# A change to a kernel

A Trainium2 kernel in Tile for eight cores. Each change is traced through the code before it is run; then its result is given, and at the end why.

## The inputs

From the reference program:

~~~python
kernel_name = 'mk_seq_postln_d1_jaxref_r4_ee6250'
~~~

The reference program's inputs, by name, type and shape, before any split over the cores:

~~~text
L0_attn_hidden: bfloat16 [16, 512, 256]
L0_attn_Wk: bfloat16 [64, 256]
L0_attn_Wv: bfloat16 [64, 256]
L0_attn_Wq: bfloat16 [64, 256]
L0_attn_Wo: bfloat16 [256, 64]
L0_attn_ckw: bfloat16 [64, 4]
L0_attn_ckb: bfloat16 [64]
L0_attn_cvw: bfloat16 [64, 4]
L0_attn_cvb: bfloat16 [64]
L0_attn_cqw: bfloat16 [64, 4]
L0_attn_cqb: bfloat16 [64]
L0_attn_mW1: bfloat16 [64, 64]
L0_attn_mW2: bfloat16 [64, 64]
L0_attn_aW: bfloat16 [64, 256]
L0_attn_ab: bfloat16 [64]
L0_attn_eW: bfloat16 [64, 256]
L0_attn_eb: bfloat16 [64]
L0_attn_tW: bfloat16 [64, 256]
L0_attn_tb: bfloat16 [64]
L0_attn_norm_g: bfloat16 [256]
L0_attn_gW: bfloat16 [256, 256]
L0_attn_gb: bfloat16 [256]
L0_ffn_gate_w: bfloat16 [8, 256]
L0_ffn_expert_w: bfloat16 [8, 256, 256]
~~~

## The kernel

This version passes the check below.

~~~python
import numpy as np
import ml_dtypes
from concourse import bass, mybir
BF = mybir.dt.bfloat16
F32 = mybir.dt.float32
U32 = mybir.dt.uint32
ACT = mybir.ActivationFunctionType
ALU = mybir.AluOpType
NB = 2
NC_ = 4
T = 128
N = NC_ * T
H = 256
D = 64
E = 8
def input_shard_spec():
    return {"L0_attn_hidden": (("core_a", "core_b", "hbm"), None, None)}
def _pack(parts):
    off, o = {}, 0
    for n, a in parts:
        off[n] = (o, o + a.shape[1])
        o += a.shape[1]
    return np.concatenate([a for _, a in parts], 1).astype(ml_dtypes.bfloat16), off
def _consts():
    iot = np.tile(np.arange(8, dtype=np.float32), (128, 1))
    return _pack([("ident", np.eye(128, dtype=np.float32)), ("iota", iot)])
KEYS = ("cf", "hq", "rt", "x1", "oh", "ot", "spt", "eta", "K", "q32", "AK", "h")
class Rec:
    FILL = 0.5
    ROUNDS = 8
    LAT = {"PE": 0.22, "DVE": 0.13, "ACT": 0.13, "POOL": 0.13, "SP": 0.0}
    def __init__(self, nc):
        self.nc = nc
        self.ops, self.meta = [], []
        self.hist = {}
        self.bank_pe = {}
        self.banks = []
        for n, e in (("vector", "DVE"), ("scalar", "ACT"), ("gpsimd", "POOL"), ("tensor", "PE"), ("sync", "SP")):
            setattr(self, n, _Eng(self, getattr(nc, n), e))
    @staticmethod
    def region(ap):
        t = ap.tensor
        es = 2 if ap.dtype == BF else 4
        a = list(ap.ap)
        row = a[0][0] if a[0][0] else 1 << 40
        p0 = ap.offset // row
        offs = [(ap.offset - p0 * row) * es]
        width = es
        dims = [(st * es, c) for st, c in a[1:] if c > 1 and st]
        if dims and dims[-1][0] == es:
            width = es * dims[-1][1]
            dims = dims[:-1]
        for st, c in dims:
            offs = [o + st * k for o in offs for k in range(c)]
        m = 0
        for o in offs:
            lo, hi = o // 4, -(-(o + width) // 4)
            m |= ((1 << (hi - lo)) - 1) << lo
        return t.name, (p0, p0 + a[0][1], m)
    def add(self, eng, fn, dur, reads, writes, lat=None, stop=None):
        i = len(self.ops)
        deps = set()
        for kind, lst in (("r", reads), ("w", writes)):
            for name, box in lst:
                for j, k, b in self.hist.get(name, ()):
                    if kind == "r" and k == "r":
                        continue
                    if b[0] < box[1] and box[0] < b[1] and b[2] & box[2]:
                        deps.add(j)
        for kind, lst in (("r", reads), ("w", writes)):
            for name, box in lst:
                h = self.hist.setdefault(name, [])
                if kind == "w":
                    h[:] = [e for e in h if not (box[0] <= e[2][0] and e[2][1] <= box[1] and not e[2][2] & ~box[2])]
                h.append((i, kind, box))
        if eng == "PE":
            for name, _ in writes:
                if name in self.bank_pe:
                    deps.add(self.bank_pe[name])
                self.bank_pe[name] = i
        deps.discard(i)
        self.banks.append(sorted({name for name, _ in reads + writes if name.startswith("ps") and name[2].isupper()}))
        self.meta.append((writes[0][0].split("_")[0] if writes else "", stop))
        self.ops.append((eng, fn, dur, deps, self.LAT[eng] if lat is None else lat))
        return i
    def issue(self):
        n = len(self.ops)
        succ = [[] for _ in range(n)]
        for i, o in enumerate(self.ops):
            for j in o[3]:
                succ[j].append(i)
        EDGE = {"DVE": {"DVE": 0.125, "ACT": 0.13, "POOL": 0.155, "PE": 0.15}, "ACT": {"ACT": 0.13, "DVE": 0.14, "POOL": 0.18, "PE": 0.17},
                "POOL": {"POOL": 0.123, "DVE": 0.07, "ACT": 0.07, "PE": 0.115}, "PE": {"PE": 0.0, "DVE": 0.2, "ACT": 0.2, "POOL": 0.2}}
        def edge(j, i):
            o = self.ops[j]
            if o[4] > 100.0:
                return 2.4 + o[4] / 350e3
            if o[4] >= 1.0:
                return o[4]
            return EDGE.get(o[0], {}).get(self.ops[i][0], 0.05)
        rank = [0.0] * n
        for i in reversed(range(n)):
            rank[i] = self.ops[i][2] + max((edge(i, k) + rank[k] for k in succ[i]), default=0.0)
        pred = [sorted(o[3]) for o in self.ops]
        def run(prio, fwd):
            nxt, prv = (succ, pred) if fwd else (pred, succ)
            left = [len(p) for p in prv]
            ready = [0.0] * n
            pend = {e: [] for e in self.LAT}
            free = {e: 0.0 for e in self.LAT}
            if fwd:
                free["POOL"] = 1.45
            dma = 0.0
            for i in range(n):
                if not left[i]:
                    pend[self.ops[i][0]].append(i)
            start = [0.0] * n
            cand = {}
            wr, rd = {}, {}
            def at(i):
                t = ready[i]
                for x in self.banks[i]:
                    if self.ops[i][0] == "PE":
                        t = max(t, rd.get(x, 0.0) + 0.17)
                    else:
                        t = max(t, wr.get(x, 0.0) + 0.2)
                return t
            for _ in range(n):
                best = None
                for e, lst in pend.items():
                    if not lst:
                        continue
                    if e not in cand:
                        when = {i: at(i) for i in lst}
                        t0 = max(free[e], min(when.values()))
                        i = max((i for i in lst if when[i] <= t0 + 1e-9), key=lambda i: prio[i])
                        for k in lst:
                            if prio[k] > prio[i] + 1.0 and when[k] < t0 + min(0.3, 0.6 * self.ops[i][2]):
                                i = k
                        cand[e] = (max(t0, when[i]), i, e)
                    if best is None or cand[e] < best:
                        best = cand[e]
                t, i, e = best
                pend[e].remove(i)
                cand.pop(e)
                start[i] = t
                free[e] = done = t + self.ops[i][2]
                if self.banks[i]:
                    cand.clear()
                    use = wr if e == "PE" else rd
                    for x in self.banks[i]:
                        use[x] = max(use.get(x, 0.0), done)
                lat = None
                if self.ops[i][4] > 100.0 and fwd:
                    dma = max(free[e] + 1.0, dma) + self.ops[i][4] / 350e3
                    done, lat = dma + 1.4, 0.0
                for k in nxt[i]:
                    g = lat if lat is not None else edge(i, k) if fwd else edge(k, i)
                    ready[k] = max(ready[k], done + g)
                    left[k] -= 1
                    if not left[k]:
                        pend[self.ops[k][0]].append(k)
                        cand.pop(self.ops[k][0], None)
            return start, max(start[i] + self.ops[i][2] for i in range(n))
        best, prio = None, rank
        for _ in range(self.ROUNDS):
            start, span = run(prio, True)
            if best is None or span < best[1]:
                best = (start, span)
            print("ROUND", span)
            back, bs = run([start[i] + self.ops[i][2] for i in range(n)], False)
            prio = [back[i] + self.ops[i][2] for i in range(n)]
        order = sorted((best[0][i], i, i) for i in range(n))
        import json
        print("PRED", best[1], {e: round(sum(o[2] for o in self.ops if o[0] == e), 1) for e in self.LAT}, "maxrank", max(rank))
        st = best[0]
        print("KEYS", "; ".join(f"{t + 8.75:.1f} {self.ops[i][0]} {self.meta[i][0]}" for t, _, i in order if self.meta[i][0] in KEYS))
        print("OPREC " + json.dumps([(round(t, 3), self.ops[i][0], self.meta[i][0], round(self.ops[i][2], 3), i, sorted(self.ops[i][3])) for t, _, i in order]))
        i = max(range(n), key=lambda i: rank[i])
        path = []
        while True:
            path.append(f"{self.ops[i][0]}:{self.meta[i][0]}@{st[i]:.1f}")
            if not succ[i]: break
            i = max(succ[i], key=lambda k: edge(i, k) + rank[k])
        print("RANKPATH", " ".join(path))
        i = max(range(n), key=lambda i: st[i] + self.ops[i][2]); path = []
        last = {}
        pe = {}
        for t, _, k in order:
            pe[k] = last.get(self.ops[k][0]); last[self.ops[k][0]] = k
        while i is not None:
            c = [(st[j] + self.ops[j][2] + edge(j, i), j, "") for j in pred[i]]
            if pe[i] is not None: c.append((st[pe[i]] + self.ops[pe[i]][2], pe[i], "*"))
            path.append(f"{self.ops[i][0]}:{self.meta[i][0]}@{st[i] + 8.75:.1f}")
            if not c: break
            m = max(c); path[-1] += m[2]; i = m[1]
        print("BLOCK", " ".join(path[::-1]))
        c0 = [(best[0][i] - 0.35, best[0][i] + self.ops[i][2] + 0.35) for i in range(n)
              if self.ops[i][0] != "PE" and any(x.startswith("psC0") for x in self.banks[i])]
        busy, open_ = 0.2, False
        for t, _, i in order:
            if self.ops[i][0] == "PE":
                if not open_ and not any(a < t and busy < b for a, b in c0):
                    for _ in range(min(16, int((t - busy) * self.FILL / 0.13))):
                        self.filler()
                if self.meta[i][0] == "psC0" and self.meta[i][1] is not None:
                    open_ = not self.meta[i][1]
                busy = t + self.ops[i][2]
            self.ops[i][1]()
class _Eng:
    def __init__(self, rec, eng, name):
        self.rec, self.eng, self.name = rec, eng, name
    def __getattr__(self, meth):
        f = getattr(self.eng, meth)
        def call(*args, **kw):
            isap = lambda v: hasattr(v, "tensor") and hasattr(v, "ap")
            aps = [("out" if k == 0 else "in", v) for k, v in enumerate(args) if isap(v)]
            if not isap(args[0] if args else None):
                aps = [("in", v) for _, v in aps]
            for k, v in kw.items():
                if isap(v):
                    aps.append(("out" if k in ("out", "accum_out") else "in", v))
            outs = [v for k, v in aps if k == "out"]
            inns = [v for k, v in aps if k == "in"]
            ptr = sum(v.shape[-1] == 1 and len(v.shape) == 2 for v in inns[1:])
            dur, lat = self.cost(meth, outs, inns, kw, ptr, args)
            rd = [self.rec.region(v) for v in inns if v.space != "DRAM"]
            wr = [self.rec.region(v) for v in outs if v.space != "DRAM"]
            if self.name == "ACT" and meth == "activation":
                fn = args[2] if len(args) > 2 else kw.get("func")
                if fn in (ACT.Silu, ACT.Tanh, ACT.Softplus):
                    rd.append(("acttable", (0, 1, 1)))
            if meth == "preload_act_table_set":
                wr.append(("acttable", (0, 1, 1)))
            return self.rec.add(self.name, lambda: f(*args, **kw), dur, rd, wr, lat, kw.get("stop"))
        return call
    def cost(self, meth, outs, inns, kw, ptr, args):
        e = self.name
        if meth == "preload_act_table_set":
            return 1.3, 0.0
        nel = lambda v: int(np.prod(v.shape[1:]))
        n = max([nel(v) for v in outs] + ([] if meth == "matmul" else [nel(v) for v in inns]))
        if meth == "dma_start":
            by = n * 2 * 128
            return (0.38 if e == "SP" else 0.52), by
        sb = all(v.space != "PSUM" for v in outs + inns)
        b2 = all(v.dtype == BF for v in outs + inns)
        acc = "accum_out" in kw
        if e == "PE":
            return max(n * 0.515e-3, 0.025), None
        if e == "ACT":
            return (0.052 if inns[0].space == "PSUM" else 0.094) + n * 0.83e-3 + 0.093 * (min(ptr, 1) + acc), None
        if e == "DVE":
            if meth == "tensor_tensor_scan":
                return 0.316, None
            if meth == "memset":
                return 0.01 + n * 0.53e-3, None
            if meth in ("tensor_tensor", "scalar_tensor_tensor"):
                fast = b2 and meth == "tensor_tensor"
                return 0.065 + n * (0.52e-3 if fast else 1.04e-3) + 0.065 * (acc or (ptr > 0 and meth != "tensor_tensor")), None
            r = (0.26e-3 if sb else 0.52e-3) if all(v.dtype == BF for v in outs + inns[:1]) else (0.52e-3 if sb else 1.04e-3)
            return 0.065 + n * r + 0.065 * ptr, None
        if meth == "memset":
            return 0.03 + n * 0.82e-3, None
        if ALU.pow in args:
            return 0.35 + 0.16 * n, None
        if meth == "tensor_copy":
            return 0.1 + n * 1.0e-3, None
        return 0.13 + n * 1.95e-3, None
def kernel(tc, ins, outs):
    nc = tc.nc
    w = {k.replace("L0_attn_", "").replace("L0_ffn_", ""): v for k, v in ins.items()}
    x = w["hidden"]
    out = outs[0]
    carr, coff = _consts()
    ctab = nc.inline_tensor(carr, name="ktab")
    R = Rec(nc)
    mm = R.tensor.matmul
    with (
        tc.sbuf_pool(name="const", bufs=1) as cp,
        tc.psum_pool(name="ps", bufs=1) as pp_,
        tc.manual_schedule(),
    ):
        PS = {n: pp_.tile([128, 512], F32, name="ps" + n) for n in ("C0", "C1", "S", "Q", "P0", "P1", "O", "Y")}
        rot = {}
        warm = cp.tile([128, 252], BF, name="warm")
        nc.vector.memset(warm[:], 0.5)
        R.filler = lambda: nc.tensor.matmul(PS["C0"][:, 260:512], lhsT=warm[:, 0:128], rhs=warm[:], start=True, stop=True)
        def ps(names, shape=(128, 512), dt=F32):
            k = rot[names] = rot.get(names, -1) + 1
            ap = PS[names[k % len(names)]][:]
            if dt == BF:
                ap = ap.bitcast(BF)
            n = int(np.prod(shape[1:]))
            ap = ap[:, 0:n]
            if len(shape) == 3:
                ap = ap.rearrange("p (a b) -> p a b", b=shape[2])
            return ap
        bufs = {}
        def sb(shape, dt, tag, n=2):
            lst, k = bufs.setdefault(tag, ([], [0]))
            if len(lst) < n:
                lst.append(cp.tile(list(shape), dt, name=f"{tag}_{len(lst)}"))
            k[0] += 1
            return lst[(k[0] - 1) % n]
        every = cp.tile([128, 3, 8, 2 * H], BF, name="every")
        every3 = cp.tile([128, 2, 8, H], BF, name="every3")
        ot = cp.tile([128, NC_, 2, H], BF, name="ot")
        cst = cp.tile([128, carr.shape[1]], BF, name="cst")
        built = {}
        def C(n):
            if n in built:
                return built[n]
            a, b = coff[n]
            return cst[:, a:b]
        def build(n, cols, fills):
            t = cp.tile([128, cols], BF, name="c_" + n)
            R.vector.memset(t[:], 0.0)
            for p0, p1, c0, c1, v in fills:
                R.vector.memset(t[p0:p1, c0:c1], v)
            built[n] = t[:]
        ident = C("ident")
        xt = cp.tile([128, NC_, NB, H], BF, name="xt")
        xr = x.rearrange("b (c p) h -> p c b h", p=T)
        wsm = cp.tile([128, 6, 128], BF, name="wsm")
        R.sync.dma_start(out=xt[:, 0], in_=xr[:, 0])
        R.scalar.preload_act_table_set("softplus")
        R.sync.dma_start(out=cst[:], in_=ctab[:, :])
        def wload(eng, i, n):
            eng.dma_start(out=wsm[:, i], in_=w[n].rearrange("d (a h) -> (d a) h", a=2))
        wload(R.sync, 3, "tW")
        wload(R.sync, 0, "Wk")
        for b in range(2):
            (R.sync, R.sync)[b].dma_start(out=xt[:, 1:4, b], in_=xr[:, 1:4, b])
        wload(R.sync, 4, "aW")
        wload(R.sync, 5, "eW")
        wload(R.sync, 1, "Wv")
        wload(R.sync, 2, "Wq")
        col = cp.tile([128, 16], BF, name="col")
        R.vector.memset(col[:], 0.0)
        colq = cp.tile([128, 8], BF, name="colq")
        R.vector.memset(colq[:], 0.0)
        aeb = cp.tile([128, 1], BF, name="aeb")
        mws = cp.tile([128, 2, 64], BF, name="mws")
        R.vector.memset(mws[:], 0.0)
        def small(dst, n, i):
            v = w[n]
            k = 4 if n.endswith("w") else 1
            R.gpsimd.dma_start(out=dst[0:64, i:i + k], in_=v[:, :] if k == 4 else v[:, None])
        small(col, "tb", 15)
        small(col, "ckw", 0)
        small(col, "ckb", 12)
        small(col, "cvw", 4)
        small(col, "cvb", 13)
        R.gpsimd.dma_start(out=aeb[0:64], in_=w["ab"][:, None])
        R.gpsimd.dma_start(out=aeb[64:128], in_=w["eb"][:, None])
        R.gpsimd.dma_start(out=mws[0:64, 0], in_=w["mW1"][:, :])
        R.gpsimd.dma_start(out=mws[0:64, 1], in_=w["mW2"][:, :])
        small(colq, "cqw", 0)
        small(colq, "cqb", 4)
        gwn = cp.tile([128, 2, H], BF, name="gwn")
        R.sync.dma_start(out=gwn[:], in_=w["gW"].rearrange("(a p) h -> p a h", p=128))
        wo = cp.tile([128, 2, D], BF, name="wo")
        R.sync.dma_start(out=wo[:], in_=w["Wo"].rearrange("(a p) d -> p a d", p=128))
        gtw = cp.tile([128, H], BF, name="gtw")
        R.vector.memset(gtw[:], 0.0)
        R.sync.dma_start(out=gtw[0:8], in_=w["gate_w"][:, :])
        gbr = cp.tile([128, H], BF, name="gbr")
        R.vector.memset(gbr[:], 0.0)
        ngc = cp.tile([128, 2], BF, name="ngc")
        ngr = cp.tile([1, H], BF, name="ngr")
        R.sync.dma_start(out=ngc[:], in_=w["norm_g"].rearrange("(a p) -> p a", p=128))
        R.sync.dma_start(out=gbr[0:1, :], in_=w["gb"][None, :])
        R.sync.dma_start(out=ngr[:], in_=w["norm_g"][None, :])
        ew = cp.tile([128, E, 2, H], BF, name="ew")
        ewr = w["expert_w"].rearrange("e (a p) h -> p e a h", p=128)
        for i in range(4):
            R.sync.dma_start(out=ew[:, 2 * i:2 * i + 2], in_=ewr[:, 2 * i:2 * i + 2])
        build("halves", 2, [(0, 64, 0, 1, 1.0), (64, 128, 1, 2, 1.0)])
        build("ths", 2, [(0, 64, 0, 1, 1 / 64), (64, 128, 1, 2, 1 / 64)])
        build("sel_a", 128, [(0, 64, 0, 128, 1 / 64)])
        build("sel_e", 128, [(64, 128, 0, 128, 1 / 64)])
        build("selh", 256, [(0, 64, 0, 64, 1 / 64), (0, 64, 192, 256, 1 / 64)])
        build("row0b", 256, [(0, 1, 0, 64, 1.0), (0, 1, 192, 256, 1.0)])
        build("row0", 128, [(0, 1, 0, 128, 1.0)])
        build("dup", 128, [])
        for b in range(2):
            R.vector.tensor_copy(C("dup")[0:64, b * 64:b * 64 + 64], ident[0:64, 0:64])
        for n, v in (("neg", -1.0), ("id2", 2.0)):
            t_ = cp.tile([128, 128], BF, name="c_" + n)
            R.vector.tensor_scalar(t_[:], ident, v, None, ALU.mult)
            built[n] = t_[:]
        cen = cp.tile([128, 2, 2, 128], BF, name="c_cen")
        R.vector.memset(cen[:], -1 / 256)
        for a in range(2):
            R.vector.tensor_scalar(cen[:, a, a], ident, -1 / 256, None, ALU.add)
        built["cen"] = cen[:].rearrange("p a b f -> p (a b f)")
        group = [("O", "P1", "Q", "S")]
        def bank(shape=(128, 512), dt=F32):
            return ps(group[0], shape, dt)
        wpad = cp.tile([128, 4, 2, 2, 128], BF, name="wpad")
        wae = cp.tile([128, 2, 128], BF, name="wae")
        for b in range(2):
            R.vector.memset(wpad[:].rearrange("p i k b d -> p (i k) b d")[:, :, b, (1 - b) * 64:(2 - b) * 64], 0.0)
        P = cp.tile([128, 4, 3 + N], BF, name="P")
        R.vector.memset(P[:, :, 0:3], 0.0)
        K = cp.tile([128, N], BF, name="K")
        V = cp.tile([128, N], BF, name="V")
        Kbd = cp.tile([128, 2, N], BF, name="Kbd")
        for b in range(2):
            R.gpsimd.memset(Kbd[(1 - b) * 64:(2 - b) * 64, b], 0.0)
        q32 = cp.tile([128, N], F32, name="q32")
        qhl = cp.tile([128, 2, N], BF, name="qhl")
        Ksq = cp.tile([128, N], BF, name="Ksq")
        spt = cp.tile([128, N], BF, name="spt")
        thae = cp.tile([128, 2, N], BF, name="thae")
        oma = cp.tile([128, 2, N], F32, name="oma")
        eta = cp.tile([128, 2, N], F32, name="eta")
        omah = cp.tile([128, N], F32, name="omah")
        etah = cp.tile([128, 3], F32, name="etah")
        MeT = cp.tile([128, NC_, 2, T], BF, name="MeT")
        CT = cp.tile([128, NC_, 2, T], BF, name="CT")
        AB = cp.tile([128, NC_, 2, T], BF, name="AB")
        ABq = cp.tile([128, NC_, 2, T], BF, name="ABq")
        G = cp.tile([128, NC_, 2, T], BF, name="G")
        GK = cp.tile([128, 3, 2, T], BF, name="GK")
        AK = cp.tile([128, 3, 2, T], BF, name="AK")
        dg = cp.tile([128, 3, 3, 128], BF, name="dg")
        kthm = cp.tile([128, NC_, 2], F32, name="kthm")
        thm = cp.tile([128, NC_, 2], F32, name="thm")
        thm2 = cp.tile([128, NC_, 2], F32, name="thm2")
        cWS = cp.tile([128, 3, 2, 2], F32, name="cWS")
        cWS2 = cp.tile([128, 3, 2, 2], F32, name="cWS2")
        ABE = cp.tile([128, 3, 3], F32, name="ABE")
        ks = cp.tile([128, 3, 2, 2, 128], BF, name="ks")
        pads = cp.tile([128, 14, 2, 128], BF, name="pads")
        hsb = [pads[:, 2 * i:2 * i + 2] for i in range(3)]
        ub = [pads[:, 6 + 2 * i:8 + 2 * i] for i in range(4)]
        hkt = cp.tile([128, 4, 2, 128], BF, name="hkt")
        hkb = [hkt[:, i] for i in range(4)]
        for b in range(2):
            o = slice((1 - b) * 64, (2 - b) * 64)
            R.vector.memset(pads[:, :, b, o], 0.0)
            R.vector.memset(ks[:].rearrange("p c s b d -> p (c s) b d")[:, :, b, o], 0.0)
            R.vector.memset(hkt[o, :, b], 0.0)
        woT = cp.tile([128, 2, H], BF, name="woT")
        R.vector.memset(woT[:].rearrange("p b d -> p (b d)"), 0.0)
        mhalf = cp.tile([128, 2], F32, name="mhalf")
        R.vector.memset(mhalf[:], -0.5)
        zeros = cp.tile([128, T], F32, name="zeros")
        R.vector.memset(zeros[:], 0.0)
        def blk(ap):
            return bass.AP(tensor=ap.tensor, offset=ap.offset, ap=[list(ap.ap[0]), [192, 2], [1, 64]])
        xT = cp.tile([128, 2, 2, N], BF, name="xT")
        def xT_chunk(c, cpy):
            pt = bank([128, 4, 128], BF)
            for i, (k, b) in enumerate(((0, 0), (0, 1), (1, 0), (1, 1))):
                R.tensor.transpose(pt[:, i], xt[:, c, b, k * 128:(k + 1) * 128], ident)
            cpy(xT[:, :, :, c * T:(c + 1) * T], pt[:].rearrange("p (k b) t -> p k b t", k=2))
        def wpad_out(i):
            flat = wpad[:, i].rearrange("p k b d -> p k (b d)")
            return flat
        def weight(i, cpy):
            pt = bank([128, 128], BF)
            R.tensor.transpose(pt[:], wsm[:, i], ident)
            src = pt[:].rearrange("p (d k) -> p k d", k=2)
            if i < 4:
                for b in range(2):
                    cpy(wpad[:, i, :, b, b * 64:b * 64 + 64], src)
            else:
                cpy(wae[:, :, (i - 4) * 64:(i - 3) * 64], src)
        vec = cp.tile([128, 16], F32, name="vec")
        bae = cp.tile([128, 1], F32, name="bae")
        xT_chunk(0, R.vector.tensor_copy)
        weight(3, R.scalar.copy)
        weight(0, R.scalar.copy)
        for c in range(1, NC_):
            xT_chunk(c, R.vector.tensor_copy)
        weight(1, R.scalar.copy)
        def proj(dst, i, cs):
            for b in range(2):
                for k in range(2):
                    mm(dst, lhsT=wpad[:, i, k, b], rhs=xT[:, k, b, cs], start=b == 0 and k == 0, stop=b == 1 and k == 1)
        full = slice(0, N)
        pv = bank()
        mm(pv[:, 0:16], lhsT=C("dup"), rhs=col[:], start=True, stop=True)
        R.vector.tensor_copy(vec[:], pv[:, 0:16])
        vecq = cp.tile([128, 8], F32, name="vecq")
        pth = bank()
        proj(pth[:], 3, full)
        R.scalar.activation(spt[:], pth[:], ACT.Softplus, bias=vec[:, 15:16], scale=1.0)
        R.scalar.preload_act_table_set("silu_and_others")
        cdiag = cp.tile([128, 3, 4, 128], BF, name="cdiag")
        def cd(i, eng):
            for j in range(4):
                sc = vec[:, 4 * i + j:4 * i + j + 1] if i < 2 else vecq[:, j:j + 1]
                eng.tensor_scalar(cdiag[:, i, j], ident, sc, None, ALU.mult)
        cd(0, R.vector)
        cd(1, R.vector)
        weight(4, R.scalar.copy)
        weight(5, R.scalar.copy)
        R.vector.tensor_scalar(bae[:], aeb[:], 0.5, None, ALU.mult)
        ST = sb([128, 5, 128], BF, "ST", 4)
        R.vector.memset(ST[:].rearrange("p i d -> p (i d)"), 0.0)
        pw = bank([128, 3, 64])
        for i, (l, r) in enumerate(((mws[:, 1], None), (C("dup"), mws[:, 1]), (mws[:, 0], None))):
            if r is None:
                lt = cp.tile([128, 2, 64], BF, name=f"mwd{i}")
                R.vector.tensor_copy(lt[:], l[:, None].to_broadcast([128, 2, 64]))
                mm(pw[:, i], lhsT=lt[:].rearrange("p b d -> p (b d)"), rhs=ident[:, 0:64], start=True, stop=True)
            else:
                mm(pw[:, i], lhsT=l, rhs=r, start=True, stop=True)
        for b in range(2):
            s = slice(b * 64, b * 64 + 64)
            R.vector.tensor_copy(ST[s, 0, s], pw[s, 0])
            R.vector.tensor_copy(ST[s, 2:4, s], pw[s, 1:3])
        def conv(i, cs0, cs1, dst, psum):
            for j in range(4):
                mm(dst, lhsT=cdiag[:, i, j], rhs=P[:, i, cs0 + j:cs1 + j], start=j == 0, stop=j == 3)
        for lo, hi in ((0, T), (T, N)):
            for i, dst in ((0, K), (1, V)):
                pp_ = bank()
                proj(pp_[:, 0:hi - lo], i, slice(lo, hi))
                (R.vector.tensor_copy if lo == 0 else R.scalar.copy)(P[:, i, 3 + lo:3 + hi], pp_[:, 0:hi - lo])
                pc = bank()
                conv(i, lo, hi, pc[:, 0:hi - lo], None)
                R.scalar.activation(dst[:, lo:hi], pc[:, 0:hi - lo], ACT.Identity, bias=vec[:, 12 + i:13 + i], scale=1.0)
            for b in range(2):
                s = slice(b * 64, b * 64 + 64)
                R.gpsimd.tensor_copy(Kbd[s, b, lo:hi], K[s, lo:hi])
            R.gpsimd.tensor_tensor(Ksq[:, lo:hi], K[:, lo:hi], K[:, lo:hi], ALU.mult)
            if lo == 0:
                for b in range(2):
                    pa = bank()
                    for k in range(2):
                        mm(pa[:], lhsT=wae[:, k], rhs=xT[:, k, b], start=k == 0, stop=k == 1)
                    R.scalar.activation(thae[:, b], pa[:], ACT.Tanh, bias=bae[:], scale=0.5)
                for b in range(2):
                    pm2 = bank()
                    mm(pm2[:], lhsT=C("sel_e"), rhs=thae[:, b], start=True, stop=True)
                    R.scalar.activation(eta[:, b], pm2[:], ACT.Copy, bias=0.5, scale=0.45)
                    pm = bank()
                    mm(pm[:], lhsT=C("sel_a"), rhs=thae[:, b], start=True, stop=True)
                    R.scalar.activation(oma[:, b], pm[:], ACT.Copy, bias=0.95, scale=-0.05)
                ph = bank()
                for b in range(2):
                    mm(ph[:], lhsT=C("selh")[:, b * 128:(b + 1) * 128], rhs=thae[:, b], start=b == 0, stop=b == 1)
                R.scalar.activation(omah[:], ph[:], ACT.Copy, bias=0.95, scale=-0.05)
                for b in range(2):
                    s = slice(b * 64, b * 64 + 64)
                    R.gpsimd.tensor_copy(etah[s], eta[s, b].rearrange("p (c t) -> p c t", t=T)[:, 1:4, 0])
        weight(2, R.vector.tensor_copy)
        pv = bank()
        mm(pv[:, 0:8], lhsT=C("dup"), rhs=colq[:], start=True, stop=True)
        R.vector.tensor_copy(vecq[:], pv[:, 0:8])
        cd(2, R.vector)
        pp_ = bank()
        proj(pp_[:], 2, full)
        R.scalar.copy(P[:, 2, 3:], pp_[:])
        R.vector.tensor_tensor(P[:, 3, 3:], pp_[:], P[:, 2, 3:], ALU.subtract)
        pc = bank()
        for j in range(4):
            for i in range(2):
                mm(pc[:], lhsT=cdiag[:, 2, j], rhs=P[:, 2 + i, j:j + N], start=j == 0 and i == 0, stop=j == 3 and i == 1)
        R.scalar.activation(q32[:], pc[:], ACT.Identity, bias=vecq[:, 4:5], scale=1.0)
        R.gpsimd.tensor_copy(qhl[:, 0], q32[:])
        R.gpsimd.tensor_tensor(qhl[:, 1], q32[:], qhl[:, 0], ALU.subtract)
        pt2 = bank()
        for c in range(NC_):
            cs = slice(c * T, (c + 1) * T)
            mm(pt2[:, 4 * c:4 * c + 2], lhsT=spt[:, cs], rhs=C("ths"), start=True, stop=True)
            mm(pt2[:, 4 * c + 2:4 * c + 4], lhsT=Ksq[:, cs], rhs=C("halves"), start=True, stop=True)
        p4 = pt2[:, 0:16].rearrange("p (c i b) -> p c i b", c=4, i=2)
        R.vector.tensor_scalar(thm[:], p4[:, :, 0], -0.01, None, ALU.mult)
        R.vector.tensor_scalar(thm2[:], p4[:, :, 0], -0.02, None, ALU.mult)
        R.vector.tensor_scalar(kthm[:], p4[:, :, 1], 0.01, None, ALU.mult)
        group[0] = ("O", "P1")
        def prep(c):
            cs = slice(c * T, (c + 1) * T)
            l = (c + 1) * T - 1
            for b in range(2):
                R.vector.tensor_tensor_scan(MeT[:, c, b], eta[:, b, cs], ident, 0.0, ALU.mult, ALU.add)
                R.vector.tensor_tensor_scan(CT[:, c, b], oma[:, b, cs], MeT[:, c, b], 0.0, ALU.mult, ALU.add)
            R.vector.tensor_tensor_scan(AB[:, c, 0], omah[:, cs], zeros[:], 1.0, ALU.mult, ALU.add)
            pb = bank()
            for b in range(2):
                mm(pb[:, 0:T], lhsT=C("row0b")[:, b * 128:(b + 1) * 128], rhs=CT[:, c, b], start=b == 0, stop=b == 1)
            if c < 3:
                for b in range(2):
                    mm(pb[:, T:T + 1], lhsT=C("row0b")[:, b * 128:(b + 1) * 128], rhs=MeT[:, c, b, T - 1:T], start=b == 0, stop=b == 1)
            R.scalar.copy(AB[:, c, 1], pb[:, 0:T])
            if c < 3:
                R.vector.tensor_copy(ABE[:, c, 0:2], AB[:, c, :, T - 1])
                R.vector.tensor_tensor(ABE[:, c, 2:3], pb[:, T:T + 1], etah[:, c:c + 1], ALU.mult)
                R.vector.tensor_tensor(cWS[:, c, 0], CT[:, c, :, T - 1], thm[:, c], ALU.mult)
                R.vector.tensor_tensor(cWS[:, c, 1], MeT[:, c, :, T - 1], eta[:, :, l + 1], ALU.mult)
                R.vector.tensor_tensor(cWS[:, c, 1], cWS[:, c, 1], thm[:, c], ALU.mult)
                R.vector.tensor_scalar(cWS2[:, c], cWS[:, c], 2.0, None, ALU.mult)
                pk = bank([128, 128], BF)
                R.tensor.transpose(pk[:], K[:, cs], ident)
                for b in range(2):
                    R.vector.tensor_tensor(ks[:, c, :, b, b * 64:b * 64 + 64],
                                            pk[:, None, b * 64:b * 64 + 64].to_broadcast([128, 2, 64]),
                                            cWS[:, c, :, b:b + 1].to_broadcast([128, 2, 64]), ALU.mult)
                ns = slice((c + 1) * T, (c + 2) * T)
                pgk = bank()
                for b in range(2):
                    mm(pgk[:, b * T:(b + 1) * T], lhsT=Kbd[:, b, cs], rhs=K[:, ns], start=True, stop=True)
                for b in range(2):
                    R.scalar.activation(GK[:, c, b], pgk[:, b * T:(b + 1) * T], ACT.Copy, scale=cWS[:, c, 0, b:b + 1])
                for i in range(2):
                    R.scalar.activation(AK[:, c, i], K[:, ns], ACT.Copy, scale=ABE[:, c, i:i + 1])
                for i in range(3):
                    R.scalar.activation(dg[:, c, i], ident, ACT.Copy, scale=ABE[:, c, i:i + 1])
        def prepq(c):
            cs = slice(c * T, (c + 1) * T)
            R.gpsimd.tensor_tensor(ABq[:, c], AB[:, c], q32[:, None, cs].to_broadcast([128, 2, T]), ALU.mult)
            pg = bank([128, 512], F32)
            for b in range(2):
                for i in range(2):
                    mm(pg[:, b * T:(b + 1) * T], lhsT=Kbd[:, b, cs], rhs=qhl[:, i, cs], start=i == 0, stop=i == 1)
            for b in range(2):
                R.vector.scalar_tensor_tensor(G[:, c, b], CT[:, c, b], thm[:, c, b:b + 1], pg[:, b * T:(b + 1) * T], ALU.mult, ALU.mult)
        gwT = cp.tile([128, 2, H], BF, name="gwT")
        gtT = cp.tile([128, 2, E], BF, name="gtT")
        ewT = cp.tile([128, 2, E, H], BF, name="ewT")
        def late_weights():
            gws = cp.tile([128, 2, H], BF, name="gws")
            ngf = cp.tile([128, 2], F32, name="ngf")
            R.gpsimd.tensor_copy(ngf[:], ngc[:])
            for a in range(2):
                R.scalar.activation(gws[:, a], gwn[:, a], ACT.Copy, scale=ngf[:, a:a + 1])
            R.gpsimd.tensor_tensor(gbr[0:1], gbr[0:1], ngr[:], ALU.mult)
            pt = ps(("Y", "P0"), [128, 4, 128], BF)
            for k in range(2):
                for a in range(2):
                    R.tensor.transpose(pt[:, 2 * k + a], gws[:, a, k * 128:(k + 1) * 128], ident)
            R.scalar.copy(gwT[:], pt[:].rearrange("p (k a) f -> p k (a f)", k=2))
            wo2 = cp.tile([128, 2, 2, D], BF, name="wo2")
            R.gpsimd.tensor_copy(wo2[:], wo[:, :, None].to_broadcast([128, 2, 2, D]))
            pt = ps(("Y", "P0"), [128, 4, 128], BF)
            for a in range(2):
                R.tensor.transpose(pt[:, a], wo2[:, a].rearrange("p b d -> p (b d)"), ident)
            for k in range(2):
                R.tensor.transpose(pt[:, 2 + k], gtw[:, k * 128:(k + 1) * 128], ident)
            for b in range(2):
                s = slice(b * 64, b * 64 + 64)
                R.vector.tensor_copy(woT[s, b].rearrange("p (a f) -> p a f", a=2), pt[s, 0:2])
            R.vector.tensor_copy(gtT[:], pt[:, 2:4, 0:8])
        def expert_weight(e):
            pe = ps(("Y", "P0"), [128, 2, H])
            for k in range(2):
                for a in range(2):
                    mm(pe[:, k], lhsT=ew[:, e, a, k * 128:(k + 1) * 128], rhs=C("cen")[:, a * H:(a + 1) * H], start=a == 0, stop=a == 1)
            R.scalar.copy(ewT[:, :, e], pe[:])
        gate = cp.tile([128, NC_, 2, H], BF, name="gate")
        def gate_chunk(c):
            pg = ps(("Y", "P0"), [128, 2, H])
            for b in range(2):
                for k in range(2):
                    mm(pg[:, b], lhsT=xT[:, k, b, c * T:(c + 1) * T], rhs=gwT[:, k], start=k == 0, stop=False)
                mm(pg[:, b], lhsT=C("row0"), rhs=gbr[:], start=False, stop=True)
            R.scalar.copy(gate[:, c], pg[:])
        def chain_z(c, ST, u):
            pz = ps(("C0", "C1"), [128, 512], F32)
            if c == 0:
                mm(pz[:, 0:128], lhsT=ST[:, 3], rhs=K[:, 0:T], start=True, stop=True)
                mm(pz[:, 128:256], lhsT=K[:, 0:T], rhs=ST[:, 3], start=True, stop=True)
                return pz
            for i in range(2):
                mm(pz[:, 0:128], lhsT=ST[:, 3 + i], rhs=AK[:, c - 1, i], start=i == 0, stop=False)
            for b in range(2):
                mm(pz[:, 0:128], lhsT=u[:, 0, b], rhs=GK[:, c - 1, b], start=False, stop=b == 1)
            for i in range(2):
                mm(pz[:, 128:256], lhsT=AK[:, c - 1, i], rhs=ST[:, 3 + i], start=i == 0, stop=False)
            for b in range(2):
                mm(pz[:, 128:256], lhsT=GK[:, c - 1, b], rhs=u[:, 0, b], start=False, stop=b == 1)
            return pz
        def state(c, ST, u, h, pp):
            hs = hsb[c]
            for b in range(2):
                R.gpsimd.tensor_tensor(hs[:, :, b, b * 64:b * 64 + 64],
                                        h[:, 1:2, b * 64:b * 64 + 64].to_broadcast([128, 2, 64]),
                                        cWS2[:, c, :, b:b + 1].to_broadcast([128, 2, 64]), ALU.mult)
            dA, dB, dE = (dg[:, c, i] for i in range(3))
            pst = ps(("S",), [128, 4, 128], F32)
            mm(pst[:, 0], lhsT=dA, rhs=ST[:, 0], start=True, stop=False)
            mm(pst[:, 0], lhsT=dB, rhs=ST[:, 1], start=False, stop=False)
            for b in range(2):
                mm(pst[:, 0], lhsT=hs[:, 0, b], rhs=u[:, 1, b], start=False, stop=b == 1)
            mm(pst[:, 2], lhsT=ST[:, 0], rhs=dA, start=True, stop=False)
            mm(pst[:, 2], lhsT=ST[:, 1], rhs=dB, start=False, stop=False)
            for b in range(2):
                mm(pst[:, 2], lhsT=u[:, 1, b], rhs=hs[:, 0, b], start=False, stop=b == 1)
            mm(pst[:, 1], lhsT=dE, rhs=ST[:, 1], start=True, stop=False)
            for b in range(2):
                mm(pst[:, 1], lhsT=hs[:, 1, b], rhs=u[:, 1, b], start=False, stop=b == 1)
            mm(pst[:, 3], lhsT=dA, rhs=ST[:, 3], start=True, stop=False)
            mm(pst[:, 3], lhsT=dB, rhs=ST[:, 4], start=False, stop=False)
            for b in range(2):
                mm(pst[:, 3], lhsT=ks[:, c, 0, b], rhs=u[:, 0, b], start=False, stop=b == 1)
            mm(pp[:, 384:512], lhsT=dE, rhs=ST[:, 4], start=True, stop=False)
            for b in range(2):
                mm(pp[:, 384:512], lhsT=ks[:, c, 1, b], rhs=u[:, 0, b], start=False, stop=b == 1)
            Sn = sb([128, 5, 128], BF, "ST", 4)
            R.scalar.copy(Sn[:, 0:3], pst[:, 0:3])
            R.scalar.copy(Sn[:, 3], pst[:, 3])
            R.scalar.copy(Sn[:, 4], pp[:, 384:512])
            return Sn
        def chain(c, pz, ST):
            cs = slice(c * T, (c + 1) * T)
            h = sb([128, 2, 128], BF, "h")
            R.scalar.activation(h[:, 0], pz[:, 0:128], ACT.Silu)
            R.scalar.activation(h[:, 1], pz[:, 128:256], ACT.Silu)
            th = sb([128, 128], BF, "th")
            R.scalar.activation(th[:], pz[:, 128:256], ACT.Tanh, scale=0.5)
            pp = ps(("C0", "C1"), [128, 512], F32)
            mm(pp[:, 0:128], lhsT=ST[:, 0], rhs=h[:, 0], start=True, stop=True)
            dpT = sb([128, 128], BF, "dpT")
            R.vector.tensor_tensor(dpT[:], pp[:, 0:128], V[:, cs], ALU.subtract)
            mm(pp[:, 256:384], lhsT=dpT[:], rhs=ST[:, 2], start=True, stop=True)
            mm(pp[:, 128:256], lhsT=V[:, cs], rhs=C("neg"), start=True, stop=False)
            mm(pp[:, 128:256], lhsT=h[:, 0], rhs=ST[:, 0], start=False, stop=True)
            sq = sb([128, 2, 128], BF, "sq")
            R.gpsimd.tensor_tensor(sq[:, 0], h[:, 0], h[:, 0], ALU.mult)
            R.scalar.activation(sq[:, 1], dpT[:], ACT.Square)
            for i in range(2):
                mm(pz[:, 256 + 2 * i:258 + 2 * i], lhsT=sq[:, i], rhs=C("halves"), start=True, stop=True)
            t1 = sb([128, 128], BF, "t1")
            sp2 = sb([128, 128], F32, "sp2")
            R.vector.scalar_tensor_tensor(t1[:], h[:, 1], 1.0, th[:], ALU.subtract, ALU.mult)
            R.vector.scalar_tensor_tensor(sp2[:], h[:, 1], 1.0, t1[:], ALU.add, ALU.subtract)
            hk = hkb[c]
            for b in range(2):
                s = slice(b * 64, b * 64 + 64)
                R.gpsimd.tensor_copy(hk[s, b], h[s, 0])
            dz = sb([128, 2, 64], F32, "dz")
            R.vector.tensor_tensor(dz[:].rearrange("p b d -> p (b d)"), pp[:, 256:384], sp2[:], ALU.mult)
            hh = sb([128, 2], F32, "hh")
            R.vector.tensor_scalar(hh[:], pz[:, 256:258], 0.04, None, ALU.mult)
            pre = sb([128, 2], F32, "pre")
            R.vector.tensor_tensor(pre[:], hh[:], pz[:, 258:260], ALU.mult)
            ss = sb([128, 2], F32, "ss")
            junk = sb([128, 2, 64], BF, "junk")
            n2 = sb([128, 2], F32, "n2")
            for b in range(2):
                R.vector.scalar_tensor_tensor(junk[:, b], dz[:, b], kthm[:, c, b:b + 1], dz[:, b], ALU.mult, ALU.mult, accum_out=ss[:, b:b + 1])
            for b in range(2):
                R.vector.tensor_scalar(n2[:, b:b + 1], ss[:, b:b + 1], pre[:, b:b + 1], 1.0, ALU.add, ALU.max)
            cf = sb([128, 2], F32, "cf")
            R.gpsimd.tensor_tensor(cf[:], n2[:], mhalf[:], ALU.pow)
            u = ub[c]
            R.vector.tensor_tensor(blk(u[:, 0]), dz[:], cf[:].unsqueeze(2).to_broadcast([128, 2, 64]), ALU.mult)
            R.vector.tensor_tensor(blk(u[:, 1]), pp[:, 128:256].rearrange("p (b d) -> p b d", b=2),
                                   cf[:].unsqueeze(2).to_broadcast([128, 2, 64]), ALU.mult)
            return u, h, hk, pp
        def query(c, ST, u, hk):
            cs = slice(c * T, (c + 1) * T)
            pq = ps(("Q",), [128, 512], F32)
            for i in range(2):
                mm(pq[:, 0:T], lhsT=ST[:, 3 + i], rhs=ABq[:, c, i], start=i == 0, stop=False)
            for b in range(2):
                mm(pq[:, 0:T], lhsT=u[:, 0, b], rhs=G[:, c, b], start=False, stop=b == 1)
            hq = sb([128, T], BF, "hq")
            R.scalar.activation(hq[:], pq[:, 0:T], ACT.Silu)
            for b in range(2):
                mm(pq[:, T + b * T:2 * T + b * T], lhsT=hk[:, b], rhs=hq[:], start=True, stop=True)
            ABh = sb([128, 2, T], BF, "ABh")
            R.vector.tensor_tensor(ABh[:], AB[:, c], hq[:][:, None].to_broadcast([128, 2, T]), ALU.mult)
            G2 = sb([128, 2, T], BF, "G2")
            for b in range(2):
                R.vector.scalar_tensor_tensor(G2[:, b], CT[:, c, b], thm2[:, c, b:b + 1], pq[:, T + b * T:2 * T + b * T], ALU.mult, ALU.mult)
            pr = pq[:, 3 * T:4 * T]
            for i in range(2):
                mm(pr, lhsT=ST[:, i], rhs=ABh[:, i], start=i == 0, stop=False)
            for b in range(2):
                mm(pr, lhsT=u[:, 1, b], rhs=G2[:, b], start=False, stop=b == 1)
            rt = sb([128, T], BF, "rt")
            R.scalar.copy(rt[:], pr)
            po = ps(("Q",), [128, 2, H], F32)
            mm(po[:].rearrange("p b f -> p (b f)"), lhsT=rt[:], rhs=woT[:].rearrange("p b f -> p (b f)"), start=True, stop=True)
            return po
        def post(c, po):
            ssq = sb([128, 3, 2], F32, "ssq")
            jk = lambda: sb([128, H], BF, "jk", 24)[:]
            for b in range(2):
                R.scalar.activation(jk(), po[:, b], ACT.Square, scale=1 / 16, accum_out=ssq[:, 0, b:b + 1])
            pg = sb([128, 2, H], F32, "pgm")
            R.vector.tensor_tensor(pg[:], po[:], gate[:, c], ALU.mult)
            tmp = sb([128, 6, 2], F32, "tmp")
            R.vector.tensor_scalar(tmp[:, 0], ssq[:, 0], 1e-6, None, ALU.add)
            rr = sb([128, 3, 2], F32, "rr")
            R.gpsimd.tensor_tensor(rr[:, 0], tmp[:, 0], mhalf[:], ALU.pow)
            y = sb([128, 2, H], F32, "y")
            for b in range(2):
                R.vector.scalar_tensor_tensor(y[:, b], pg[:, b], rr[:, 0, b:b + 1], xt[:, c, b], ALU.mult, ALU.add, accum_out=tmp[:, 1, b:b + 1])
            for b in range(2):
                R.scalar.activation(jk(), y[:, b], ACT.Square, scale=1 / 16, accum_out=ssq[:, 1, b:b + 1])
            R.vector.tensor_scalar(tmp[:, 2], tmp[:, 1], 1 / H, None, ALU.mult)
            R.vector.tensor_tensor(tmp[:, 3], tmp[:, 2], tmp[:, 2], ALU.mult)
            R.vector.scalar_tensor_tensor(tmp[:, 4], ssq[:, 1], 1e-5, tmp[:, 3], ALU.add, ALU.subtract)
            R.gpsimd.tensor_tensor(rr[:, 1], tmp[:, 4], mhalf[:], ALU.pow)
            x1 = sb([128, 2, H], BF, "x1")
            for b in range(2):
                R.vector.tensor_scalar(x1[:, b], y[:, b], tmp[:, 2, b:b + 1], rr[:, 1, b:b + 1], ALU.subtract, ALU.mult)
            pt = ps(("P1",), [128, 4, 128], BF)
            for i, (k, b) in enumerate(((0, 0), (0, 1), (1, 0), (1, 1))):
                R.tensor.transpose(pt[:, i], x1[:, b, k * 128:(k + 1) * 128], ident)
            x1T = sb([128, 2, 2, T], BF, "x1T")
            R.scalar.copy(x1T[:], pt[:].rearrange("p (k b) t -> p k b t", k=2))
            psc = ps(("P1",), [128, 512], F32)[:, 256:272]
            for b in range(2):
                for k in range(2):
                    mm(psc[:, b * 8:b * 8 + 8], lhsT=x1T[:, k, b], rhs=gtT[:, k], start=k == 0, stop=k == 1)
            oh = sb([128, 2, E], BF, "oh")
            m8 = sb([128, 2, E], F32, "m8")
            ix = sb([128, 2, E], U32, "ix")
            ixf = sb([128, 2], F32, "ixf")
            for b in range(2):
                R.vector.max(m8[:, b], psc[:, b * 8:b * 8 + 8])
            for b in range(2):
                R.vector.max_index(ix[:, b], m8[:, b], psc[:, b * 8:b * 8 + 8])
            R.vector.tensor_copy(ixf[:], ix[:, :, 0])
            for b in range(2):
                R.vector.tensor_scalar(oh[:, b], C("iota"), ixf[:, b:b + 1], None, ALU.is_equal)
            pyb = [ps((n,), [128, 512], F32)[:, 0:H] for n in ("Y", "P0")]
            for b in range(2):
                pb = ps(("S" if c > 1 and b else "O",), [128, E, T], BF)
                for e in range(E):
                    R.tensor.transpose(pb[:, e], oh[:, b, e:e + 1].to_broadcast([128, 128]), ident)
                xm = sb([128, 2, E, T], BF, "xm")
                for k in range(2):
                    R.vector.tensor_tensor(xm[:, k], pb[:], x1T[:, k, b][:, None].to_broadcast([128, E, T]), ALU.mult)
                for k in range(2):
                    mm(pyb[b][:, k * 128:(k + 1) * 128], lhsT=x1T[:, k, b], rhs=C("id2"), start=k == 0, stop=False)
                for k in range(2):
                    for e in range(E):
                        mm(pyb[b], lhsT=xm[:, k, e], rhs=ewT[:, k, e], start=False, stop=(e == E - 1 and k == 1))
                R.scalar.activation(jk(), pyb[b], ACT.Square, scale=1 / 16, accum_out=ssq[:, 2, b:b + 1])
                R.vector.tensor_scalar(tmp[:, 5, b:b + 1], ssq[:, 2, b:b + 1], 1e-5, None, ALU.add)
                R.gpsimd.tensor_tensor(rr[:, 2, b:b + 1], tmp[:, 5, b:b + 1], mhalf[:, 0:1], ALU.pow)
                R.scalar.activation(ot[:, c, b], pyb[b], ACT.Copy, scale=rr[:, 2, b:b + 1])
                if c == 3:
                    send(c, b)
            if c < 3:
                send(c, None)
        outr = out.rearrange("g (c p) h -> c p g h", p=T)
        box = []
        def send(c, b):
            cc_i = c if b is None else c + b
            if b is None:
                src = ot[:, c].rearrange("p b h -> p (b h)")
                dst = every[:, c]
            else:
                src = ot[:, c, b]
                dst = every3[:, b]
            def go():
                cc = box[0]
                cc.remote_dma_broadcast_einops(dst, src, remote_sem=cc.sems[cc_i], repeat="R p f -> S p R f")
                cc.wait_inc(cc.sems[cc_i], 16, acquire=[dst])
            R.add("POOL", go, 0.3, [R.region(src)], [R.region(dst)], lat=6.0)
            if b is None:
                ev = dst.rearrange("p r (b h) -> p (r b) h", b=2)
                for i in range(2):
                    R.sync.dma_start(out=outr[c][:, 8 * i:8 * i + 8], in_=ev[:, 8 * i:8 * i + 8])
            else:
                R.sync.dma_start(out=outr[c].rearrange("p (r b) h -> p b r h", b=2)[:, b], in_=dst)
        pz = chain_z(0, ST, None)
        u, h, hk, pp = chain(0, pz, ST)
        prep(0)
        prep(1)
        prepq(0)
        late_weights()
        for c in range(NC_):
            ST0, u0, hk0 = ST, u, hk
            if c < 3:
                pz = chain_z(c + 1, ST, u)
                ST = state(c, ST, u, h, pp)
                u, h, hk, pp = chain(c + 1, pz, ST)
            if c == 0:
                for i in range(1, NC_):
                    if i > 1:
                        prep(i)
                    prepq(i)
                for i in range(NC_):
                    gate_chunk(i)
                for e in range(E):
                    expert_weight(e)
            po = query(c, ST0, u0, hk0)
            post(c, po)
        with tc.collective(replica_groups=[list(range(8))], shared_outs=[every[:], every3[:]], sems=NC_ + 1) as cc:
            box.append(cc)
            R.issue()
~~~

## The check

Each version is built for the chip and then run in the instruction-level simulator with its race detector on. The run must end, and the outputs must be finite and agree with the reference within bounds. A version can fail by a data race, a semaphore race, a deadlock, NaN or inf, wrong values, a read of memory that it has not written, or a refusal by the build. The simulator fills memory that was never written with NaN and refuses most reads of bytes that still belong to an earlier tile. Tile gives a tile its slot at its first write; tiles of one tag take their slots in the order in which the code first writes them, while other ready work may be reordered; a deadlock over slots is found when the kernel is built. The race detector takes semaphore waits and drains, with what follows from them, as order. Queue order serves between TensorE's matmuls and transposes, except in the row-tile case below; on another engine it does not order a compute instruction's write after an earlier compute instruction's read, whatever the distance. It also counts as data races, when nothing orders them, two engines on one PSUM bank and 32-partition quadrant, reads included; two matmuls from different row tiles of one tiling mode into one bank and quadrant; and two Pool instructions in which different Q7 cores both read or both write the same 16 partitions, the cores being counted from each operand's start partition. A wait on an engine's compute instruction covers its earlier compute instructions. Most reads of SBUF or PSUM bytes last written under another tensor's name are refused, padding included.

## Change 1, to the kernel above

~~~diff
--- before.py
+++ after.py
@@ -1,6 +1,7 @@
 import numpy as np
 import ml_dtypes
 from concourse import bass, mybir
+from concourse.libnrt import PhysicalAddress, get_dma_mask_from_physical, logical_to_physical_core_id
 BF = mybir.dt.bfloat16
 F32 = mybir.dt.float32
 U32 = mybir.dt.uint32
@@ -24,7 +25,6 @@
 def _consts():
     iot = np.tile(np.arange(8, dtype=np.float32), (128, 1))
     return _pack([("ident", np.eye(128, dtype=np.float32)), ("iota", iot)])
-KEYS = ("cf", "hq", "rt", "x1", "oh", "ot", "spt", "eta", "K", "q32", "AK", "h")
 class Rec:
     FILL = 0.5
     ROUNDS = 8
@@ -167,34 +167,9 @@
             start, span = run(prio, True)
             if best is None or span < best[1]:
                 best = (start, span)
-            print("ROUND", span)
             back, bs = run([start[i] + self.ops[i][2] for i in range(n)], False)
             prio = [back[i] + self.ops[i][2] for i in range(n)]
         order = sorted((best[0][i], i, i) for i in range(n))
-        import json
-        print("PRED", best[1], {e: round(sum(o[2] for o in self.ops if o[0] == e), 1) for e in self.LAT}, "maxrank", max(rank))
-        st = best[0]
-        print("KEYS", "; ".join(f"{t + 8.75:.1f} {self.ops[i][0]} {self.meta[i][0]}" for t, _, i in order if self.meta[i][0] in KEYS))
-        print("OPREC " + json.dumps([(round(t, 3), self.ops[i][0], self.meta[i][0], round(self.ops[i][2], 3), i, sorted(self.ops[i][3])) for t, _, i in order]))
-        i = max(range(n), key=lambda i: rank[i])
-        path = []
-        while True:
-            path.append(f"{self.ops[i][0]}:{self.meta[i][0]}@{st[i]:.1f}")
-            if not succ[i]: break
-            i = max(succ[i], key=lambda k: edge(i, k) + rank[k])
-        print("RANKPATH", " ".join(path))
-        i = max(range(n), key=lambda i: st[i] + self.ops[i][2]); path = []
-        last = {}
-        pe = {}
-        for t, _, k in order:
-            pe[k] = last.get(self.ops[k][0]); last[self.ops[k][0]] = k
-        while i is not None:
-            c = [(st[j] + self.ops[j][2] + edge(j, i), j, "") for j in pred[i]]
-            if pe[i] is not None: c.append((st[pe[i]] + self.ops[pe[i]][2], pe[i], "*"))
-            path.append(f"{self.ops[i][0]}:{self.meta[i][0]}@{st[i] + 8.75:.1f}")
-            if not c: break
-            m = max(c); path[-1] += m[2]; i = m[1]
-        print("BLOCK", " ".join(path[::-1]))
         c0 = [(best[0][i] - 0.35, best[0][i] + self.ops[i][2] + 0.35) for i in range(n)
               if self.ops[i][0] != "PE" and any(x.startswith("psC0") for x in self.banks[i])]
         busy, open_ = 0.2, False
@@ -856,8 +831,14 @@
                 dst = every3[:, b]
             def go():
                 cc = box[0]
-                cc.remote_dma_broadcast_einops(dst, src, remote_sem=cc.sems[cc_i], repeat="R p f -> S p R f")
-                cc.wait_inc(cc.sems[cc_i], 16, acquire=[dst])
+                for arm in tc.SwitchCoreId([mybir.EngineType.Pool]):
+                    rank = arm.logical % 8
+                    ids = [logical_to_physical_core_id(arm.logical - rank + r, arm.node_id_4) for r in range(8)]
+                    root = PhysicalAddress.from_phys(ids[0], node_id=arm.node_id_4)
+                    masks = [get_dma_mask_from_physical(i, ids[0]) for i in ids]
+                    cc.remote_dma(dst[:, rank], src, remote_sem=cc.sems[cc_i], pid=root.pnc, routing_id=root.rid, dma_engine_mask=masks[rank])
+                    if rank == 0:
+                        cc.wait_inc(cc.sems[cc_i], sum(m.bit_count() for m in masks), acquire=[dst])
             R.add("POOL", go, 0.3, [R.region(src)], [R.region(dst)], lat=6.0)
             if b is None:
                 ev = dst.rearrange("p r (b h) -> p (r b) h", b=2)
~~~

### Trace

1. The diff, in order.
 - Import hunk: adds `PhysicalAddress`, `get_dma_mask_from_physical`, `logical_to_physical_core_id`. No buffer.
 - `KEYS` removed: a name used only by a print.
 - `issue()` hunk: drops the prints, `import json`, and the path walks. Names touched: `st`, `path`, `last`, `pe`, `c`, `m`.
 - `go()` hunk: the broadcast from `ot` into `every`/`every3` becomes one `remote_dma` per core arm, into slot `dst[:, rank]` of core 0. The `wait_inc` on `cc.sems[cc_i]` moves under `if rank == 0`.

2. Does any surviving line need a removed name? After the hunk, `order` is built from `best`. The `c0` list uses `best`, `self.ops` and `self.banks`. The filler loop uses `order`, `busy`, `open_` and `self.meta`. None of them reads `st`, `pe`, `last`, `path` or `json`. `KEYS` was read only in the deleted print. `edge`, `succ` and `pred` are still used by `run`. The chosen schedule is `best[0]`, which no removed line changed, so the issue order of all compute is identical.

3. Shapes of the new transfer. For c = 0, 1, 2: `dst = every[:, c]` is [128, 8, 512], so `dst[:, rank]` is [128, 512]. `src = ot[:, c].rearrange("p b h -> p (b h)")` is [128, 512]. For c = 3: `dst = every3[:, b]` is [128, 8, 256], the slice is [128, 256], and `src = ot[:, c, b]` is [128, 256]. Both sides are BF, so there is no cast. Rank 0 fills bytes 0..1023 of the row, rank 4 fills 4096..5119, and rank 7 fills 7168..8191. All 8 KiB are covered once, without overlap. Partitions come from dim 0 with 128 rows. These shapes close.

4. Semaphore indices. `cc_i` takes 0, 1, 2 for whole chunks, then 3 and 4 for c = 3 with b = 0, 1. `sems=NC_ + 1` gives five, so each transfer group has its own semaphore. No later group can fill the count of an earlier one, which is the hazard the Trainium skill's DMA page describes for in-flight transfers sharing a semaphore.

5. Is the awaited count the one that arrives? The eight senders use `masks[rank]`, and the root waits for `sum(m.bit_count() for m in masks)`. Each arm builds `ids` from `arm.logical - rank + r`, the same base for every rank of a group, so all arms compute the same `ids` and the same masks. If each engine in a mask posts one increment, the total at the root equals the wait exactly. The removed line waited for 16 over eight senders, a count tied to the broadcast's own engine split and not to this one. The body of `remote_dma` is left out. The printed arithmetic is self-consistent, and no mismatch shows.

6. Can the root hang or race? At the root, all eight contributions target core 0, its own included through rank 0. The wait acquires `dst`. The `R.sync.dma_start` that reads `dst` is recorded after `R.add("POOL", go, ..., [R.region(src)], [R.region(dst)])`, so the recorder places it after `go`. The read of `every` at the root then follows the acquire. Nothing in the kernel writes `every` or `every3` locally, and each chunk has its own part, so no local write meets an incoming one. `ot[:, c, b]` is written once per (c, b), so a source still in flight is never overwritten. The root side closes.

7. What reaches cores 1 to 7? Every arm uses `root = PhysicalAddress.from_phys(ids[0], ...)` with `pid=root.pnc` and `routing_id=root.rid`. Arm rank 1 sends to core 0, arm rank 4 sends to core 0, and arm rank 7 sends to core 0. No arm names any other destination. Before the change, the einops broadcast had an S axis over receivers and every core waited. Now the `every` of cores 1 to 7 receives nothing, for all of c = 0, 1, 2 and both halves of c = 3.

8. Do those cores read it anyway? The stores stand outside the switch and outside any rank test: `R.sync.dma_start(out=outr[c][:, 8 * i:8 * i + 8], in_=ev[:, 8 * i:8 * i + 8])`, and for c = 3 `in_=dst`. They are issued on all eight cores. Is there another writer of `every`, such as a memset? Its printed uses are the `cp.tile` line, the `send` slices and `shared_outs`. None of them writes locally. On core 1, then, the first store copies 128 rows of bytes nobody wrote, which the simulator has filled with NaN. The bytes belong to no earlier tile, since `cp` has bufs=1 and the tile is held throughout, so the refusal over another tile's bytes does not apply. The NaN moves into core 1's `out`.

9. Does the check look at the `out` of cores 1 to 7? The kernel prints only `input_shard_spec`, for the hidden input. No line states how outputs are collected. If only the root's output is compared, the NaN goes unseen and the result is correct, since core 0 gets the same values as before. If every core's copy is compared, or NaN is flagged when moved, the run fails. The earlier version produced the full output on every core, so both readings agree with its passing. The deciding line is left out.

10. Remaining places. `arm.node_id_4` and `SwitchCoreId([mybir.EngineType.Pool])` are builder names whose bodies are not printed. The switch runs on the Pool queue, as the broadcast did, and the neighbouring Pool operations touch `rr`, `tmp` and the like, not `dst`. Non-root arms hold only the send, so no core waits on a semaphore that is never raised. The Trainium skill does not say how a remote DMA's mask relates to its increments.

11. Weighing. Compute order, shapes, semaphore counts and the root's read all close. The one exposed fact is that seven cores store unwritten `every`/`every3` into their outputs, on every schedule. On the printed lines this puts NaN into an output. An unwritten-memory refusal at the same store is the next possibility. A pass requires that only core 0's output counts, which the explicit root design suggests but no printed line shows. The forecast is a narrow lean to NaN in the outputs of cores 1 to 7.

Verdict before the run: it produces NaN or inf (chance of passing: 46 in 100).

### Result

The version read memory that it had not written, or went out of bounds.

~~~text
concourse.bass_interp.WorkerFailure: Worker process crashed during simulation: 3 (exit code 1), 6 (exit code 1)
Worker 3 raised RuntimeError: Attempt to read data for sbuf tensor every_112 (id: 7) accessed memory that's uninitialized
(The other workers' errors are in this exception's `raised`, and on stderr.)
~~~

## Trying a fix

Steps 7 and 8 found this fault. Worker 3's message names `every_112`, the tile `every`: `root` sends every slice to core 0, while core 2 still runs `R.sync.dma_start(out=outr[c]...)`. Workers 6 and 3 crashed. The repair gives the stores, `every3` included, to rank 0 only.

~~~diff
--- before.py
+++ after.py
@@ -822,4 +822,10 @@
         outr = out.rearrange("g (c p) h -> c p g h", p=T)
         box = []
+        def store(o, v):
+            def put():
+                for arm in tc.SwitchCoreId([mybir.EngineType.SP]):
+                    if arm.logical % 8 == 0:
+                        nc.sync.dma_start(out=o, in_=v)
+            R.add("SP", put, 0.38, [R.region(v)], [], lat=int(np.prod(v.shape[1:])) * 256)
         def send(c, b):
             cc_i = c if b is None else c + b
@@ -844,7 +850,7 @@
                 ev = dst.rearrange("p r (b h) -> p (r b) h", b=2)
                 for i in range(2):
-                    R.sync.dma_start(out=outr[c][:, 8 * i:8 * i + 8], in_=ev[:, 8 * i:8 * i + 8])
+                    store(outr[c][:, 8 * i:8 * i + 8], ev[:, 8 * i:8 * i + 8])
             else:
-                R.sync.dma_start(out=outr[c].rearrange("p (r b) h -> p b r h", b=2)[:, b], in_=dst)
+                store(outr[c].rearrange("p (r b) h -> p b r h", b=2)[:, b], dst)
         pz = chain_z(0, ST, None)
         u, h, hk, pp = chain(0, pz, ST)
~~~

Cores 1 to 7 no longer read either gathered tile, and the root's store still waits for its acquired count. The recorder keeps the same region, duration and byte count, so its order stands. The main risk is an output on those cores that stays unwritten and may be compared. An empty arm on SP, the sender's mask or the count at the root may also bring a second fault. The root design makes a pass slightly likelier than not. Chance of passing: 56 in 100.

The patched version passed the check.

The run confirms that keeping both stores on core 0 cures the fault, though not on a chip, where the patched version was not run. It gives up `out` on cores 1 to 7, which the check did not need; that was a guess at left-out lines. In the first cause, "`root` sends every slice to core 0" is false: each arm sends its own slice, and `root` is the destination.

## Why change 1 failed

The rule comes from the message and from the stated check on unwritten memory: a core's `dma_start` may read an SBUF receive buffer only where something has been written to it, by a transfer or locally. Before change 1 the push to every receiver protected these stores.

On a chip nothing would refuse the read; stale SBUF bytes would go to `out` on seven cores (not run). Whether that hurts depends on how the outputs are used, which is not printed.

The trace in hindsight. The forecast was not right as worded: it named NaN in the outputs, but the read itself was refused. Steps 7 and 8 reached the cause and decided the case.

Step 8 is false where "The NaN moves into core 1's `out`": the read of `every` raises an error before anything is stored. Step 9 is false in "the NaN goes unseen and the result is correct", and step 11 errs in "A pass requires that only core 0's output counts" if that is taken as enough: the refusal comes whichever outputs are compared. "The deciding line is left out" in step 9 is false too, since the printed check already fails a read of unwritten memory, and so is "On the printed lines this puts NaN into an output" in step 11. Step 10 is right that no core hangs, but not because non-root arms "hold only the send": a read after the join does wait there, for a count that the join pads. The slot bytes in step 3 are right for chunks 0 to 2 only: in `every3` a slot is 512 bytes and the eight slots of a half fill 4 KiB.

Step 9 also asked how outputs are collected, which is not printed. The patched version passed with stores on core 0 alone, which settles that the check does not need the other cores' stores. It also keeps the count that step 5 left open on the body of `remote_dma`.

To carry over. When a broadcast becomes a gather to one core, check that each later read of the receive buffer runs only on a core where the bytes it reads have been written. A simulator that tracks unwritten bytes stops at most reads of them, whatever happens to the output.
